# A change to a kernel

A Trainium2 kernel in raw Bass. Each change is traced through the code before it is run; then its result is given, and at the end why.

## The kernel

This version passes the check below. Parts that the changes do not touch are left out, as marked.

~~~python
from contextlib import ExitStack
import numpy as np
import concourse.bass as bass
from concourse import mybir
P = 128
ALU = mybir.AluOpType
ACT = mybir.ActivationFunctionType
F32 = mybir.dt.float32
F32R = mybir.dt.float32r
BF16 = mybir.dt.bfloat16
I32 = mybir.dt.int32
L = 3
EPS = 1e-5
FAR = 65536.0
APART = 1048576.0
EDGES = P - 1
def reach(eng, sem, count):
# ... lines 18 to 24 stand in the diff
    EP = ET * P
    NT = -(-(N + ET) // P)
    assert D == 512 and ET % 2 == 0 and NT > ET and N < 2 ** 15
    edge_units = [(t, t + 1) for t in range(0, ET, 2)]
    plain_units = [tuple(range(t, min(t + 2, NT))) for t in range(ET, NT, 2)]
    UL = len(edge_units) + len(plain_units)
    UNITS = L * UL
# ... lines 32 to 39 left out
    EDGE_AT = [l * UL + ORDER.index(tiles) for l in range(L) for tiles in edge_units]
    class Unit:
        def __init__(self, no):
            self.no = no
            self.exists = 0 <= no < UNITS
            if not self.exists:
                return
            self.l, self.pos = divmod(no, UL)
            self.tiles = ORDER[self.pos]
            self.n = len(self.tiles)
            self.edge = self.tiles[0] < ET
            self.ahead = NT * self.l + AHEAD[self.pos]
            self.upto = self.ahead + self.n
            self.r2, self.r3 = no % 2, no % 3
            self.eno = len(edge_units) * self.l + self.tiles[0] // 2
            self.ring, self.lap = self.pos % OB, self.pos // OB
            self.o_ahead, self.o_upto = self.ahead - NT * (L - 1), self.upto - NT * (L - 1)
# ... lines 57 to 63 left out
    with ExitStack() as ctx:
        def sb(name, shape, dt=F32, where=ctx):
            return where.enter_context(nc.sbuf_tensor(name, shape, dt))
        def sem(name):
            return ctx.enter_context(nc.semaphore(name))
        OB = 6
        wide = [P, KC, D]
        w_hi, w_lo = [None] * (2 * L), [None] * (2 * L)
        for w in range(2, 2 * L):
            w_hi[w], w_lo[w] = sb(f"w_hi{w}", wide, F32R), sb(f"w_lo{w}", wide, F32R)
        stage = sb("stage", wide)
        w_neg = sb("w_neg", [P, KC])
        ident = sb("ident", [P, P])
# ... lines 77 to 91 stand in the diff
        hT_lo = [sb(f"hT_lo{i}", [P, 2, KC, P], F32R) for i in range(2)]
# ... lines 93 to 106 stand in the diff
        same = [sb(f"same{i}", [P, P]) for i in range(2)]
        over = [sb(f"over{i}", [P, P]) for i in range(2)]
        sumT = [sb(f"sumT{i}", [P, KC, P]) for i in range(2)]
        sT_hi = [sb(f"sT_hi{i}", [P, KC, P], F32R) for i in range(2)]
        sT_lo = [sb(f"sT_lo{i}", [P, KC, P], F32R) for i in range(2)]
# ... lines 112 to 121 left out
        is_end = sb("is_end", [P, ET])
        apart = sb("apart", [P, ET])
        offs = sb("offs", [P, ET])
        rank = sb("rank", [P, ET])
# ... lines 126 to 132 left out
        zeros = sb("zeros", [P, ET])
# ... lines 134 to 144 left out
        edge_rows = room[0][:, 0:3 * P].bitcast(I32).rearrange("t (c p) -> t c p", c=3)
        rowf = room[0][:, 3 * P:6 * P].rearrange("t (c p) -> t c p", c=3)
        rows_out = room[0][:, 6 * P:8 * P].rearrange("t (c p) -> t c p", c=2)
        edge_no, first, run = room[1][:, 0:P], room[1][:, P:2 * P], room[1][:, 2 * P:3 * P]
        runs_ahead = sb("runs_ahead", [1, ET + 1])
        ahead_col = sb("ahead_col", [ET, 1])
        TRI, TILE_ROW, PLACE_ROW = 0, P, P + NT + 1
        EDGE_NO, SLOT_NO, DEAD = 2 * P + NT + 1, 2 * P + NT + 1 + ET, 2 * P + 2 * NT + 1 + ET
        tri = const[:, TRI:TRI + P]
# ... lines 154 to 160 left out
        o_sb = [sb(f"o_sb{i}", [P, 2, D]) for i in range(OB)]
        ps_t = ctx.enter_context(nc.psum_tensor("ps_t", [P, 2, D], F32))
        ps_z = [ctx.enter_context(nc.psum_tensor(f"ps_z{i}", [P, 2, D], F32)) for i in range(2)]
# ... lines 164 to 169 stand in the diff
        BATCHES = -(-ET // BATCH)
        KNOWN_SLOT = [EDGE_AT[BATCH // 2 * b] - 4 for b in range(BATCHES)]
        EARLY, HALF = 18, 11
        NODE_SLOT = [2 + t if t < EARLY else EDGE_AT[(t - EARLY) // 2] + 1 + t % 2 for t in range(ET)]
        PLACES = EDGE_AT[1:HALF] + [T + i for T in EDGE_AT[HALF:len(edge_units)] for i in range(3)] + [UL, UL + 1, UL + 2]
        PUT_SLOT = PLACES[:ET]
        COUNT_SLOT = 0
        COUNTS_A_SLOT = 3
        TABLE_SLOT = COUNT_SLOT + 1 + -(-ET // COUNTS_A_SLOT)
# ... lines 179 to 190 stand in the diff
        nodes_found = [sem(f"nodes_found{b}") for b in range(BATCHES)]
        slots_put, src_found, keys_known = sem("slots_put"), sem("src_found"), sem("keys_known")
        nodes_known, table_turned, table_done = sem("nodes_known"), sem("table_turned"), sem("table_done")
        x_in = [[sem(f"x_in{i}_{j}") for j in range(2)] for i in range(3)]
        h_in = [sem(f"h_in{i}") for i in range(3)]
# ... lines 196 to 211 stand in the diff
            def load_weight(w):
                if w == 1:
                    sp.wait_ge(turned, 1)
                if w > 0:
                    sp.wait_ge(w_low, KC * w)
                sp.dma_start(stage[:], wT[w].rearrange("(c p) k -> p c k", p=P)).then_inc(stage_in, 16)
            def spread(vector, count):
                return vector.rearrange("(a d) -> a d", a=1).to_broadcast([count, vector.shape[0]])
            def store_x(u):
                if u.l > 0:
                    return
                for j in range(u.n):
                    sp.wait_ge(x_in[u.r3][j], 16 * (u.no // 3 + 1))
                sp.dma_start(rows(xp_dram, u), hin[u.r3][:, 0:u.n, :]).then_inc(xp_stored[u.r3], 16)
            def load_h(u):
# ... lines 227 to 229 left out
                sp.wait_ge(turned, u.no - 2)
                sp.wait_ge(h_stored[source % 3], 16 * (source // 3 + 1))
                if u.no - 3 < UL:
                    sp.wait_ge(xp_stored[u.r3], 16 * uses(u.r3, 3, UL))
                sp.dma_start(hin[u.r3][:, 0:u.n, :], rows(h_dram[u.l - 1], u)).then_inc(h_in[u.r3], 16)
            def load_rowtab(u):
                if not u.edge:
                    return
                if u.eno == 0:
                    sp.wait_ge(rowtab_stored, 16)
# ... lines 240 to 244 left out
            def store_h(u):
                if u.l == L - 1:
                    return
                sp.wait_ge(h_done, u.no + 1)
                sp.dma_start(rows(h_dram[u.l], u), hout[u.r3][:, 0:u.n, :]).then_inc(h_stored[u.r3], 16)
            def load_residual(u):
                if u.l < L - 1:
                    return
                if u.pos == 0:
                    sp.wait_ge(z_ready, NT)
                    for r in range(3):
                        sp.wait_ge(xp_stored[r], 16 * uses(r, 3, UL))
                for j in range(2):
                    reach(sp, o_put[u.ring][j], 16 * u.lap)
                sp.dma_start(o_sb[u.ring][:, 0:u.n, :], rows(xp_dram, u)).then_inc(xr_in[u.ring], 16)
            sp.dma_start(edge_cols[:], edge_cols_in).then_inc(cols_in, 16)
            sp.dma_start(const[:], const_in).then_inc(const_in_sem, 16)
            sp.dma_start(ident[:], ident_in).then_inc(ident_in_sem, 16)
            load_weight(0)
# ... lines 264 to 273 stand in the diff
                sp.dma_start(shift[:, l, :], spread(b[l], P)).then_inc(affine_in, 16)
            sp.wait_ge(table_done, 1)
# ... lines 276 to 283 stand in the diff
                for w, at in W_SLOT.items():
                    if T == at - 4:
                        load_weight(w)
                if T == TABLE_SLOT + 2:
                    sp.wait_ge(table_done, 3)
                    sp.dma_start(slot_dram[0:P * P, :].rearrange("(t p) c -> t (p c)", p=P),
# ... lines 290 to 292 left out
        def tensor_program(pe):
# ... lines 294 to 305 left out
            def turn(u):
                if u.l == 0:
                    for j in range(u.n):
                        pe.wait_ge(x_in[u.r3][j], 16 * (u.no // 3 + 1))
                else:
                    pe.wait_ge(h_in[u.r3], 16 * (u.no // 3 + 1 - uses(u.r3, 3, UL)))
                reach(pe, low, u.no)
                for j in range(u.n):
                    for k in range(KC):
                        mm = pe.transpose(ps_t[:, j, k * P:(k + 1) * P], hin[u.r3][:, j, k * P:(k + 1) * P], ident[:])
                mm.then_inc(turned, 1)
            def sum_messages(u, j):
# ... lines 318 to 322 left out
                pe.wait_ge(m_in[j], 16 * (u.eno + 1))
                reach(pe, e_carry, 2 * u.eno + j - 1)
                for k in range(KC):
# ... lines 326 to 337 stand in the diff
                    return
                if j == 0:
# ... lines 340 to 353 stand in the diff
                if not u.edge:
                    return
# ... lines 356 to 380 stand in the diff
                    turn(ahead)
                for i in range(ET):
                    if T == COUNT_SLOT + 1 + i // COUNTS_A_SLOT:
# ... lines 384 to 396 left out
                if T == TABLE_SLOT + 1:
                    pe.wait_ge(count_read, 2)
                    turn_table([(0, P), (P, NT)])
        def scalar_program(act):
            def center(w, c):
# ... lines 402 to 409 stand in the diff
                act.wait_ge(w_mean, KC * w + c + 1)
# ... lines 411 to 420 stand in the diff
                act.wait_ge(turned, u.no + 1)
                reach(act, z_ready, Unit(u.no - 2).upto if u.no >= 2 else 0)
                nc.scalar.copy(hT_hi[u.r2][:, 0:u.n].rearrange("p j k n -> p (j k n)"),
                               ps_t[:, 0:u.n, :].rearrange("p j d -> p (j d)")).then_inc(high, 1)
# ... lines 425 to 451 stand in the diff
                act.wait_ge(e_carry, 2 * u.eno + j + 1)
                if u.eno > 0:
                    before = Unit(EDGE_AT[u.eno - 1])
                    act.wait_ge(z_ready, before.ahead + j + 1)
                nc.scalar.copy(sT_hi[j][:], sumT[j][:]).then_inc(e_high, 1)
            def sign_tile(t):
                i = ET + t
                act.wait_ge(counted, i - HB + 1)
# ... lines 460 to 520 stand in the diff
                for t in range(ET):
                    if T == COUNT_SLOT + t // COUNTS_A_SLOT:
                        if t == 0:
                            act.wait_ge(keys_known, 1)
                        sign_tile(t)
                if ahead.exists:
# ... lines 527 to 531 left out
        def gpsimd_program(pool):
            def add_diagonal(w):
                pool.wait_ge(stage_in, 16 * (w + 1))
                pool.wait_ge(ident_in_sem, 16)
                for c in range(KC):
                    diag = stage[:, c, c * P:(c + 1) * P]
                    ins = nc.gpsimd.tensor_tensor(diag, diag, ident[:], ALU.add)
                ins.then_inc(w_diag, 1)
            def gather_x(u):
# ... lines 541 to 546 left out
                for j, t in enumerate(u.tiles):
                    pool.indirect_dma_start(hin[u.r3][:, j, :], None, x,
                                            bass.IndirectOffsetOnAxis(node_get[:, t:t + 1], 0)).then_inc(x_in[u.r3][j], 16)
# ... lines 550 to 557 left out
            def gather_messages(u):
# ... lines 559 to 562 left out
                if u.l > 0 and u.tiles[0] == 0:
                    for r in range(3):
                        pool.wait_ge(h_stored[r], 16 * uses(r, 3, UL * u.l))
                reach(pool, e_summed, 2 * u.eno)
                for j, t in enumerate(u.tiles):
# ... lines 568 to 591 stand in the diff
                for j, t in enumerate(u.tiles):
                    pool.wait_ge(o_done, u.o_ahead + j + 1)
                    pool.indirect_dma_start(out, bass.IndirectOffsetOnAxis(node_put[:, t:t + 1], 0),
                                            o_sb[u.ring][:, j, :], None,
# ... lines 596 to 609 stand in the diff
                    u = Unit(T + ahead)
                    if u.exists:
                        stage_(u)
                for t in range(ET):
                    if T == NODE_SLOT[t]:
# ... lines 615 to 618 left out
                    if T == PUT_SLOT[t]:
                        if t == 0:
                            pool.wait_ge(slot_stored, 32)
                        if t % BATCH == 0:
                            pool.wait_ge(nodes_known, 2 + t // BATCH)
                        pool.indirect_dma_start(slot_dram, bass.IndirectOffsetOnAxis(node_put[:, t:t + 1], 0),
# ... lines 625 to 631 stand in the diff
            for ring in range(OB):
                for j in range(2):
                    pool.wait_ge(o_put[ring][j], 16 * len([p for p in range(ring, UL, OB) if len(ORDER[p]) > j]))
        def vector_program(dve):
            steps = [0, 0]
            def then(ins):
                steps[0] += 1
                ins.then_inc(prep, 1)
                dve.wait_ge(prep, steps[0])
            def then_row(ins):
                steps[1] += 1
                ins.then_inc(row_step, 1)
                dve.wait_ge(row_step, steps[1])
# ... lines 645 to 655 left out
            def split_weight(w, c):
                dve.wait_ge(w_high, KC * w + c + 1)
                nc.vector.scalar_tensor_tensor(w_lo[w][:, c, :], stage[:, c, :], w_neg[:, c:c + 1],
                                               w_hi[w][:, c, :].bitcast(F32), ALU.add, ALU.subtract).then_inc(w_low, 1)
            def find_edge_nodes(b):
                at = slice(BATCH * b, min(BATCH * (b + 1), ET))
                dve.wait_ge(nodes_found[b], 16 * len(range(ET)[at]))
# ... lines 663 to 665 left out
                then(nc.vector.tensor_tensor(offs[:, at], offs[:, at], fcol[:, at], ALU.add))
                then(nc.vector.tensor_scalar(node_get[:, at], offs[:, at], 0.0, float(N - 1), ALU.max, ALU.min))
                nc.vector.tensor_tensor(node_put[:, at], offs[:, at], dead_far[:, at], ALU.add).then_inc(nodes_known, 1)
            def take_low(u):
                dve.wait_ge(high, u.no + 1)
                nc.vector.tensor_tensor(hT_lo[u.r2][:, 0:u.n].rearrange("p j k n -> p (j k n)"),
# ... lines 672 to 695 stand in the diff
                dve.wait_ge(rt_in, 16 * (u.eno + 1))
                reach(dve, e_summed, 2 * u.eno)
                for j, t in enumerate(u.tiles):
                    nc.vector.scalar_tensor_tensor(over[j][:], rowtab[:, j, 0, :], dlast[:, t:t + 1], rowtab[:, j, 1, :],
                                                   ALU.is_equal, ALU.mult)
                    nc.vector.scalar_tensor_tensor(same[j][:], rowtab[:, j, 0, :], dcol[:, t:t + 1], rowtab[:, j, 1, :],
                                                   ALU.is_equal, ALU.mult).then_inc(e_same, 1)
            def carry(u, j):
# ... lines 704 to 706 left out
                if u.tiles[j] == 0:
                    nc.vector.tensor_copy(sumT[j][:].rearrange("p k n -> p (k n)"), ps_s[j][:]).then_inc(e_carry, 1)
# ... lines 709 to 713 left out
                for k in range(KC):
                    ins = nc.vector.scalar_tensor_tensor(sumT[j][:, k, :], over[j][:], sumT[1 - j][:, k, P - 1:P],
                                                         ps_s[j][:, k * P:(k + 1) * P], ALU.mult, ALU.add)
                ins.then_inc(e_carry, 1)
            def take_sum_low(u, j):
# ... lines 719 to 721 left out
                nc.vector.tensor_tensor(sT_lo[j][:], sumT[j][:], sT_hi[j][:].bitcast(F32), ALU.subtract).then_inc(e_low, 1)
            def out_sum(u):
                if u.l < L - 1:
                    return
# ... lines 726 to 739 stand in the diff
            then(nc.vector.tensor_copy(ncol[:], edge_cols[:, 1, :]))
            then(nc.vector.tensor_tensor(is_end[:], dcol[:], ncol[:], ALU.not_equal))
            dve.wait_ge(const_in_sem, 16)
            then(nc.vector.tensor_scalar(apart[:], is_end[:], -APART, APART, ALU.mult, ALU.add))
            then(nc.vector.tensor_copy(tile_row, const[:, TILE_ROW:TILE_ROW + NT + 1]))
# ... lines 745 to 754 stand in the diff
            for i in range(ET):
                split_tile(i)
            then(nc.vector.tensor_scalar(table[:], slot_no, total[:, 0:1], None, ALU.subtract))
            dve.wait_ge(counted, ET)
            then(nc.vector.tensor_tensor(table[:], table[:], count_a, ALU.add))
            steps[0] += 1
            nc.vector.tensor_tensor(table[:], table[:], count_b, ALU.subtract).then_inc(prep, 1)
# ... lines 762 to 771 left out
            nc.vector.tensor_copy(table_int[0:ET, 0, :], ps_s[0][0:ET, 0:P]).then_inc(table_done, 1)
            then(nc.vector.tensor_tensor(key[1][:], dcol[:], apart[:], ALU.add))
            split_key(1)
            then(nc.vector.tensor_scalar(key_hi[1][:], key_hi[1][:], -1.0, -0.5, ALU.mult, ALU.add))
            nc.vector.tensor_scalar(key_lo[1][:], key_lo[1][:], -1.0, 0.5, ALU.mult, ALU.add).then_inc(keys_known, 1)
            dve.wait_ge(rows_in, 16 * 3)
            then_row(nc.vector.tensor_copy(rowf, edge_rows))
            then_row(nc.vector.tensor_tensor(first, rowf[:, 0, :], rowf[:, 1, :], ALU.not_equal))
# ... lines 780 to 789 stand in the diff
            nc.vector.memset(rows_out[:, 1, P - 1:P], 1.0)
# ... lines 791 to 807 stand in the diff
                if u.exists:
                    take_sum_low(u, 0)
                    take_sum_low(u, 1)
# ... lines 811 to 827 stand in the diff
                if T == TABLE_SLOT:
                    then(nc.vector.tensor_scalar(table[:], slot_no, total[:, 0:1], float(-EP // 2), ALU.add, ALU.add))
                    dve.wait_ge(counted, 2 * ET)
                    for part_, scale in ((signs_a[:, 0:NT], -0.25), (signs_a[:, 1:NT + 1], -0.25),
# ... lines 832 to 835 left out
                if T == TABLE_SLOT + 2:
                    dve.wait_ge(table_turned, 2)
                    nc.vector.tensor_copy(table_int[:, 0, :], ps_s[0][:, 0:P]).then_inc(table_done, 1)
                    nc.vector.tensor_copy(table_int[0:NT - P, 1, :], ps_s[0][0:NT - P, P:2 * P]).then_inc(table_done, 1)
# ... lines 840 to 845 left out
def kernel(**inputs):
# ... lines 847 to 850 left out
    def given(name, array):
        array = np.ascontiguousarray(array)
        arrays[f"in_{name}"] = array
        return nc.dram_tensor(f"in_{name}", array.shape, mybir.dt.from_np(array.dtype), kind="ExternalInput").ap()
    x_in, src_in, dst_in = inputs["x"], np.asarray(inputs["src"]), np.asarray(inputs["dst"])
    N, E = x_in.shape[0], src_in.shape[0]
    ET = -(-E // EDGES)
# ... lines 858 to 865 left out
    after = np.append(dst_in[1:], np.int32(-5)).astype(np.int32)
    ahead = np.append(np.int32(-6), dst_in[:-1]).astype(np.int32)
# ... lines 868 to 871 left out
    edge_rows = np.stack([d_row, p_row, tiled(after, -2, -7)], 1)
    number = np.arange(ET * EDGES, dtype=np.float32).reshape(ET, EDGES)
    number = np.concatenate([number, number[:, -1:]], 1)
# ... lines 875 to 878 left out
    const = np.concatenate([np.triu(np.ones((P, P), np.float32), 1), same_row(np.arange(NT + 1)), same_row(np.arange(P)),
                            number.T, np.arange(NT * P, dtype=np.float32).reshape(NT, P).T, dead], 1)
    x = given("x", x_in)
    wT = []
    for l in range(L):
# ... lines 884 to 893 stand in the diff
~~~

## The check

Each version is built for the chip and then run in the instruction-level simulator with its race detector on. The run must end, and the outputs must be finite and agree with the reference within bounds. A version can fail by a data race, a semaphore race, a deadlock, NaN or inf, wrong values, a read of memory that it has not written, or a refusal by the build. The simulator fills memory that was never written with NaN and refuses most reads of bytes that still belong to an earlier tile.

## Change 1, to the kernel above

~~~diff
--- before.py
+++ after.py
@@ -18,7 +18,7 @@
     if count > 0:
         eng.wait_ge(sem, count)
 def build_program(nc, x, wT, bl, g, b, a_prelu, ident_in, const_in, edge_cols_in, edge_last_in, edge_rows_in,
-                  edge_no_in, row_select_in, out):
+                  edge_no_in, out):
     N, D = x.shape
     KC = D // P
     ET = edge_cols_in.shape[2]
@@ -77,15 +77,13 @@
         const = sb("const", [P, const_in.shape[1]])
         gain = sb("gain", [P, L, D])
         shift = sb("shift", [P, L, D])
-        bias_rows = sb("bias_rows", [P, L - 1, D])
-        bias_full = sb("bias_full", [P, D], F32R)
-        bias_raw = sb("bias_raw", [2, D])
+        bias_rows = sb("bias_rows", [P, L, D])
+        nought = sb("nought", [P, D], F32R)
         bias_neg = sb("bias_neg", [P, L])
-        row_select = sb("row_select", [2, 1])
         ones_full = sb("ones_full", [P, P], F32R)
         slope = sb("slope", [P, 1])
-        slope_less = sb("slope_less", [P, 1])
-        minus_half = sb("minus_half", [P, 2])
+        sign = sb("sign", [P, 1])
+        minus_half = sb("minus_half", [P, 4])
         eps = sb("eps", [P, 1])
         hin = [sb(f"hin{i}", [P, 2, D]) for i in range(3)]
         hT_hi = [sb(f"hT_hi{i}", [P, 2, KC, P], F32R) for i in range(2)]
@@ -93,14 +91,11 @@
         y = [sb(f"y{i}", [P, 2, D]) for i in range(2)]
         hout = [sb(f"hout{i}", [P, 2, D]) for i in range(3)]
         junk = [sb(f"junk{i}", [P, D]) for i in range(2)]
-        ssq = [sb(f"ssq{i}", [P, 2]) for i in range(2)]
-        veps = [sb(f"veps{i}", [P, 2]) for i in range(2)]
-        rstd = [sb(f"rstd{i}", [P, 2]) for i in range(2)]
+        ssq = [sb(f"ssq{i}", [P, 4]) for i in range(2)]
+        veps = [sb(f"veps{i}", [P, 4]) for i in range(2)]
+        rstd = [sb(f"rstd{i}", [P, 4]) for i in range(2)]
         osum = [sb(f"osum{i}", [P, 2]) for i in range(OB)]
-        ossq = [sb(f"ossq{i}", [P, 2]) for i in range(OB)]
         oneg = [sb(f"oneg{i}", [P, 2]) for i in range(OB)]
-        oveps = [sb(f"oveps{i}", [P, 2]) for i in range(OB)]
-        orstd = [sb(f"orstd{i}", [P, 2]) for i in range(OB)]
         omove = [sb(f"omove{i}", [P, 2]) for i in range(OB)]
         msg = [sb(f"msg{i}", [P, D]) for i in range(2)]
         rowtab = sb("rowtab", [P, 2, 2, P])
@@ -164,6 +159,8 @@
         ps_s = [ctx.enter_context(nc.psum_tensor(f"ps_s{i}", [P, D], F32)) for i in range(2)]
         count_a, count_b = ps_s[0][:, 0:NT], ps_s[1][:, 0:NT]
         signs_a, signs_b = ps_s[0][:, 0:NT + 1], ps_s[1][:, 0:NT + 1]
+        ends_ahead, ends_in_all = ps_s[0][:, 2 * P:2 * P + ET], ps_s[1][:, 2 * P:2 * P + ET]
+        last_runs, ahead_turned = ps_s[1][0:1, 3 * P:3 * P + ET], ps_s[1][0:ET, 3 * P + ET:3 * P + ET + 1]
         W_SLOT = {1: 3, 2: 24, 3: 32, 4: 40, 5: 48}
         W_DIAG = (2, 4)
         BATCH = 8
@@ -179,12 +176,16 @@
         SRC_AHEAD = 6
         assert all(NODE_SLOT[t] < KNOWN_SLOT[t // BATCH] < PUT_SLOT[t] for t in range(ET)) and TABLE_SLOT + 3 < LEAD - 1 and PUT_SLOT[0] > TABLE_SLOT + 4
         assert len(PUT_SLOT) == ET and PUT_SLOT[-1] + 2 < EDGE_AT[len(edge_units)] - SRC_AHEAD
+        def stats(T):
+            last, old = Unit(T - 1), Unit(T - 4)
+            if old.exists and old.l < L - 1:
+                old = Unit(-1)
+            return last, old, slice(0 if last.exists else 2, 4 if old.exists else 2)
         ident_in_sem, const_in_sem = sem("ident_in_sem"), sem("const_in_sem")
         cols_in, rows_in, affine_in, bias_in = sem("cols_in"), sem("rows_in"), sem("affine_in"), sem("bias_in")
-        stage_in, w_mean, w_high, w_low, w_diag = (
-            sem("stage_in"), sem("w_mean"), sem("w_high"), sem("w_low"), sem("w_diag"))
-        bias_mean, bias_moved, bias_high, bias_done = (
-            sem("bias_mean"), sem("bias_moved"), sem("bias_high"), sem("bias_done"))
+        stage_in, w_mean, w_high, w_low, w_diag, w_signed = (
+            sem("stage_in"), sem("w_mean"), sem("w_high"), sem("w_low"), sem("w_diag"), sem("w_signed"))
+        bias_mean, bias_moved, seeded, filled = sem("bias_mean"), sem("bias_moved"), sem("seeded"), sem("filled")
         ready, prep, small, row_step = sem("ready"), sem("prep"), sem("small"), sem("row_step")
         split_out, counted, count_read = sem("split_out"), sem("counted"), sem("count_read")
         rowtab_stored, node_stored, slot_stored = sem("rowtab_stored"), sem("node_stored"), sem("slot_stored")
@@ -196,16 +197,16 @@
         xp_stored = [sem(f"xp_stored{i}") for i in range(3)]
         h_stored = [sem(f"h_stored{i}") for i in range(3)]
         turned, high, low, z_ready = sem("turned"), sem("high"), sem("low"), sem("z_ready")
-        biased, squared, veps_done, rstd_done = sem("biased"), sem("squared"), sem("veps_done"), sem("rstd_done")
-        gained, shifted, parted, h_done = sem("gained"), sem("shifted"), sem("parted"), sem("h_done")
+        squared, veps_done, rstd_done = sem("squared"), sem("veps_done"), sem("rstd_done")
+        gained, shifted, h_done, affine_signed = sem("gained"), sem("shifted"), sem("h_done"), sem("affine_signed")
         rt_in = sem("rt_in")
         m_in = [sem(f"m_in{j}") for j in range(2)]
         e_same, e_summed, e_carry, e_high, e_low = (
             sem("e_same"), sem("e_summed"), sem("e_carry"), sem("e_high"), sem("e_low"))
         xr_in = [sem(f"xr_in{i}") for i in range(OB)]
         o_put = [[sem(f"o_put{i}_{j}") for j in range(2)] for i in range(OB)]
-        o_summed, o_mean, o_squared, o_veps = sem("o_summed"), sem("o_mean"), sem("o_squared"), sem("o_veps")
-        o_root, o_move, o_done = sem("o_root"), sem("o_move"), sem("o_done")
+        o_summed, o_mean, o_squared = sem("o_summed"), sem("o_mean"), sem("o_squared")
+        o_move, o_done = sem("o_move"), sem("o_done")
         def rows(dram, u):
             return dram[P * u.tiles[0]:P * (u.tiles[0] + u.n), :].rearrange("(j p) d -> p j d", p=P)
         def sync_program(sp):
@@ -264,10 +265,8 @@
             sp.dma_start(edge_rows, edge_rows_in).then_inc(rows_in, 16)
             sp.dma_start(edge_no, edge_no_in).then_inc(rows_in, 16)
             sp.dma_start(dlast[:], spread(edge_last_in, P)).then_inc(rows_in, 16)
-            for l in range(L - 1):
+            for l in range(L):
                 sp.dma_start(bias_rows[:, l, :], spread(bl[l], P)).then_inc(bias_in, 16)
-            sp.dma_start(bias_raw[:], spread(bl[L - 1], 2)).then_inc(bias_in, 16)
-            sp.dma_start(row_select[:], row_select_in).then_inc(bias_in, 16)
             sp.dma_start(slope[:], spread(a_prelu, P)).then_inc(affine_in, 16)
             for l in range(L):
                 sp.dma_start(gain[:, l, :], spread(g[l], P)).then_inc(affine_in, 16)
@@ -276,8 +275,8 @@
             sp.dma_start(node_dram.rearrange("(t p) c -> t (p c)", p=P), table_int[0:ET, 0, :]).then_inc(node_stored, 16)
             sp.wait_ge(row_step, 12)
             sp.dma_start(rowtab_dram, rows_out.rearrange("t c p -> t (c p)")).then_inc(rowtab_stored, 16)
-            for T in range(-5, UNITS + 3):
-                for stage_, ahead in ((store_x, 2), (load_h, 3), (load_residual, -1), (load_rowtab, 5), (store_h, -3)):
+            for T in range(-5, UNITS + 2):
+                for stage_, ahead in ((store_x, 2), (load_h, 3), (load_residual, -1), (load_rowtab, 5), (store_h, -2)):
                     u = Unit(T + ahead)
                     if u.exists:
                         stage_(u)
@@ -326,12 +325,11 @@
                     mm = pe.matmul(ps_s[j][:, k * P:(k + 1) * P], msg[j][:, k * P:(k + 1) * P], same[j][:],
                                    start=True, stop=True)
                 mm.then_inc(e_summed, 1)
-            def mm3(acc, a_hi, a_lo, w, start, stop):
+            def mm3(acc, a_hi, a_lo, w, stop):
                 for k in range(KC):
                     for a, ww in ((a_hi, w_hi[w]), (a_hi, w_lo[w]), (a_lo, w_hi[w])):
-                        mm = pe.matmul(acc, a[:, k, :], ww[:, k, :], start=start,
+                        mm = pe.matmul(acc, a[:, k, :], ww[:, k, :], start=False, skip_group_check=True,
                                        stop=stop and k == KC - 1 and a is a_lo)
-                        start = False
                 return mm
             def product_self(u, j):
                 if j >= u.n:
@@ -340,14 +338,8 @@
                     pe.wait_ge(low, u.no + 1)
                     if u.pos == 0:
                         pe.wait_ge(w_low, KC * (2 * u.l + 1))
-                        if u.l == L - 1:
-                            pe.wait_ge(bias_done, 1)
-                reach(pe, gained, Unit(u.no - 2).ahead + j + 1 if u.no >= 2 else 0)
-                acc = ps_z[u.r2][:, j, :]
-                own_bias = u.l == L - 1
-                if own_bias:
-                    pe.matmul(acc, ones_full[:], bias_full[:], start=True, stop=False)
-                mm = mm3(acc, hT_hi[u.r2][:, j], hT_lo[u.r2][:, j], 2 * u.l, not own_bias, not u.edge)
+                pe.wait_ge(filled, u.ahead + j + 1)
+                mm = mm3(ps_z[u.r2][:, j, :], hT_hi[u.r2][:, j], hT_lo[u.r2][:, j], 2 * u.l, not u.edge)
                 if not u.edge:
                     mm.then_inc(z_ready, 1)
             def product_mean(u, j):
@@ -356,25 +348,29 @@
                 if u.tiles[0] == 0 and j == 0:
                     pe.wait_ge(w_low, KC * (2 * u.l + 2))
                 pe.wait_ge(e_low, 2 * u.eno + j + 1)
-                mm3(ps_z[u.r2][:, j, :], sT_hi[j], sT_lo[j], 2 * u.l + 1, False, True).then_inc(z_ready, 1)
+                mm3(ps_z[u.r2][:, j, :], sT_hi[j], sT_lo[j], 2 * u.l + 1, True).then_inc(z_ready, 1)
             def turn_table(parts):
                 for j, (t0, t1) in enumerate(parts):
                     mm = pe.transpose(ps_s[0][0:t1 - t0, j * P:(j + 1) * P], table[:, t0:t1], ident[:])
                 mm.then_inc(table_turned, 1)
+            pe.wait_ge(ready, 1)
+            for acc in ps_z:
+                for j in range(2):
+                    mm = pe.matmul(acc[:, j, :], ones_full[:], nought[:], start=True, stop=True)
+            mm.then_inc(seeded, 1)
             pe.wait_ge(const_in_sem, 16)
             pe.wait_ge(ident_in_sem, 16)
             pe.wait_ge(prep, 3)
-            pe.matmul(ps_z[0][:, 0, 0:ET], tri, is_end[:], start=True, stop=True)
-            pe.wait_ge(ready, 1)
-            pe.matmul(ps_z[0][:, 1, 0:ET], ones_full[:].bitcast(F32), is_end[:], start=True, stop=True).then_inc(small, 1)
+            pe.matmul(ends_ahead, tri, is_end[:], start=True, stop=True)
+            pe.matmul(ends_in_all, ones_full[:].bitcast(F32), is_end[:], start=True, stop=True).then_inc(small, 1)
             for i in range(ET):
                 count_tile(i)
             pe.wait_ge(count_read, 1)
             turn_table([(0, ET)])
             pe.wait_ge(row_step, 4)
-            pe.transpose(ps_z[1][0:1, 0, 0:ET], run[:, P - 1:P], ident[0:ET, 0:ET]).then_inc(small, 1)
+            pe.transpose(last_runs, run[:, P - 1:P], ident[0:ET, 0:ET]).then_inc(small, 1)
             pe.wait_ge(row_step, 5)
-            pe.transpose(ps_z[1][0:ET, 1, 0:1], runs_ahead[0:1, 0:ET], ident[0:1, 0:1]).then_inc(small, 1)
+            pe.transpose(ahead_turned, runs_ahead[0:1, 0:ET], ident[0:1, 0:1]).then_inc(small, 1)
             for T in range(-1, UNITS):
                 ahead, u = Unit(T + 1), Unit(T)
                 if ahead.exists:
@@ -402,8 +398,7 @@
                 act.wait_ge(stage_in, 16 * (w + 1))
                 if w > 0:
                     act.wait_ge(squared, Unit(W_SLOT[w] + c).ahead)
-                if w in W_DIAG:
-                    act.wait_ge(w_diag, W_DIAG.index(w) + 1)
+                reach(act, w_signed, w - 1)
                 reach(act, w_low, KC * (w - 1) + c + 1)
                 nc.scalar.activation(junk[0][:], stage[:, c, :], ACT.Identity, scale=-1.0 / D,
                                      accum_out=w_neg[:, c:c + 1]).then_inc(w_mean, 1)
@@ -411,10 +406,8 @@
                 nc.scalar.activation(w_hi[w][:, c, :], stage[:, c, :], ACT.Identity,
                                      bias=w_neg[:, c:c + 1]).then_inc(w_high, 1)
             def center_bias(l):
-                rows_ = bias_rows[:, l, :] if l < L - 1 else bias_raw[:]
-                mean = bias_neg[:, l:l + 1] if l < L - 1 else bias_neg[0:2, l:l + 1]
-                nc.scalar.activation(junk[0][:] if l < L - 1 else junk[0][0:2, :], rows_, ACT.Identity, scale=-1.0 / D,
-                                     accum_out=mean).then_inc(bias_mean, 1)
+                rows_, mean = bias_rows[:, l, :], bias_neg[:, l:l + 1]
+                nc.scalar.activation(junk[0][:], rows_, ACT.Identity, scale=-1.0 / D, accum_out=mean).then_inc(bias_mean, 1)
                 act.wait_ge(bias_mean, l + 1)
                 nc.scalar.activation(rows_, rows_, ACT.Identity, bias=mean).then_inc(bias_moved, 1)
             def take_high(u):
@@ -425,27 +418,25 @@
             def square(u, j):
                 if j >= u.n:
                     return
-                if u.l < L - 1:
-                    act.wait_ge(biased, u.ahead + j + 1)
-                else:
-                    act.wait_ge(z_ready, u.ahead + j + 1)
+                act.wait_ge(z_ready, u.ahead + j + 1)
                 reach(act, veps_done, u.no - 1)
                 reach(act, squared, Unit(u.no - 1).ahead + j + 1 if u.no > 0 else 0)
                 nc.scalar.activation(junk[j][:], ps_z[u.r2][:, j, :], ACT.Square,
                                      accum_out=ssq[u.r2][:, j:j + 1]).then_inc(squared, 1)
-            def variance(u):
-                act.wait_ge(squared, u.upto)
-                reach(act, rstd_done, u.no - 1)
-                nc.scalar.activation(veps[u.r2][:, 0:u.n], ssq[u.r2][:, 0:u.n], ACT.Identity, scale=1.0 / D,
+            def variance(T):
+                last, old, at = stats(T)
+                if last.exists:
+                    act.wait_ge(squared, last.upto)
+                if old.exists:
+                    act.wait_ge(o_squared, old.o_upto)
+                reach(act, rstd_done, T - 2)
+                nc.scalar.activation(veps[(T - 1) % 2][:, at], ssq[(T - 1) % 2][:, at], ACT.Identity, scale=1.0 / D,
                                      bias=eps[:, 0:1]).then_inc(veps_done, 1)
-            def part(u):
-                act.wait_ge(shifted, u.no + 1)
-                if u.no - 3 < UL * (L - 1):
-                    reach(act, h_stored[u.r3], 16 * (u.no // 3))
-                else:
-                    act.wait_ge(o_summed, Unit(u.no - 3).o_upto)
-                nc.scalar.activation(hout[u.r3][:, 0:u.n, :], y[u.r2][:, 0:u.n, :], ACT.Relu,
-                                     scale=-1.0).then_inc(parted, 1)
+            def fill(u, j):
+                if j >= u.n:
+                    return
+                reach(act, gained, Unit(u.no - 2).ahead + j + 1 if u.no >= 2 else 0)
+                nc.scalar.copy(ps_z[u.r2][:, j, :], bias_rows[:, u.l, :]).then_inc(filled, 1)
             def take_sum_high(u, j):
                 if not u.edge:
                     return
@@ -460,61 +451,48 @@
                 nc.scalar.activation(tiles_above[i % HB], tile_row, ACT.Sign, bias=key_hi[1][:, t:t + 1])
                 nc.scalar.activation(places_from[i % HB], place_row, ACT.Sign,
                                      bias=key_lo[1][:, t:t + 1]).then_inc(split_out, 1)
-            def out_mean(u):
-                if u.l < L - 1:
-                    return
-                act.wait_ge(o_summed, u.o_upto)
-                nc.scalar.activation(oneg[u.ring][:, 0:u.n], osum[u.ring][:, 0:u.n], ACT.Copy,
-                                     scale=-1.0 / D).then_inc(o_mean, 1)
             def out_square(u, j):
                 if u.l < L - 1 or j >= u.n:
                     return
                 act.wait_ge(o_mean, u.pos + 1)
                 if u.pos == 0:
                     act.wait_ge(w_low, 2 * L * KC)
-                reach(act, o_veps, u.pos - 1)
+                reach(act, veps_done, u.no + 2)
                 nc.scalar.activation(stage[:, 2 * u.r2 + j, :], o_sb[u.ring][:, j, :], ACT.Square, bias=oneg[u.ring][:, j:j + 1],
-                                     accum_out=ossq[u.ring][:, j:j + 1]).then_inc(o_squared, 1)
-            def out_variance(u):
-                if u.l < L - 1:
-                    return
-                act.wait_ge(o_squared, u.o_upto)
-                nc.scalar.activation(oveps[u.ring][:, 0:u.n], ossq[u.ring][:, 0:u.n], ACT.Identity, scale=1.0 / D,
-                                     bias=eps[:, 0:1]).then_inc(o_veps, 1)
+                                     accum_out=ssq[(u.no + 3) % 2][:, 2 + j:3 + j]).then_inc(o_squared, 1)
             def out_norm(u, j):
                 if u.l < L - 1 or j >= u.n:
                     return
                 act.wait_ge(o_move, u.pos + 1)
                 nc.scalar.activation(o_sb[u.ring][:, j, :], o_sb[u.ring][:, j, :], ACT.Identity,
-                                     scale=orstd[u.ring][:, j:j + 1], bias=omove[u.ring][:, j:j + 1]).then_inc(o_done, 1)
+                                     scale=rstd[(u.no + 3) % 2][:, 2 + j:3 + j], bias=omove[u.ring][:, j:j + 1]).then_inc(o_done, 1)
             for c in range(KC):
                 center(0, c)
-            act.wait_ge(bias_in, 16 * (L + 1))
+            act.wait_ge(bias_in, 16 * L)
             for l in range(L):
                 center_bias(l)
             act.wait_ge(bias_moved, L)
-            act.wait_ge(ready, 1)
-            nc.scalar.copy(bias_full[0:2, :], bias_raw[:]).then_inc(bias_high, 1)
-            for T in range(-1, UNITS + 5):
+            act.wait_ge(seeded, 1)
+            for T in range(-1, UNITS + 4):
                 last, ahead, u = Unit(T - 1), Unit(T + 1), Unit(T)
                 if last.exists:
                     square(last, 1)
-                    variance(last)
+                if 0 < T < UNITS + 4:
+                    variance(T)
                 if ahead.exists:
                     take_high(ahead)
-                old = Unit(T - 2)
-                if old.exists:
-                    part(old)
-                old = Unit(T - 5)
+                old = Unit(T - 4)
                 if old.exists:
                     out_norm(old, 0)
                     out_norm(old, 1)
-                old = Unit(T - 4)
+                if ahead.exists:
+                    fill(ahead, 0)
+                old = Unit(T - 3)
                 if old.exists:
-                    out_mean(old)
                     out_square(old, 0)
                     out_square(old, 1)
-                    out_variance(old)
+                if ahead.exists:
+                    fill(ahead, 1)
                 for w, at in W_SLOT.items():
                     if at <= T < at + KC:
                         center(w, T - at)
@@ -568,24 +546,26 @@
                     index = edge_cols[:, 2, t:t + 1] if u.l == 0 else src_slot[:, t:t + 1]
                     pool.indirect_dma_start(msg[j][:], None, x if u.l == 0 else h_dram[u.l - 1],
                                             bass.IndirectOffsetOnAxis(index, 0)).then_inc(m_in[j], 16)
-            def root(u):
-                pool.wait_ge(veps_done, u.no + 1)
-                reach(pool, gained, Unit(u.no - 2).upto if u.no >= 2 else 0)
-                nc.gpsimd.tensor_tensor(rstd[u.r2][:, 0:u.n], veps[u.r2][:, 0:u.n], minus_half[:, 0:u.n],
+            def root(T):
+                last, old, at = stats(T)
+                pool.wait_ge(veps_done, T)
+                before, old_before, _ = stats(T - 2)
+                if before.exists:
+                    pool.wait_ge(gained, before.upto)
+                if old_before.exists:
+                    pool.wait_ge(o_done, old_before.o_upto)
+                nc.gpsimd.tensor_tensor(rstd[(T - 1) % 2][:, at], veps[(T - 1) % 2][:, at], minus_half[:, at],
                                         ALU.pow).then_inc(rstd_done, 1)
+                if old.exists:
+                    pool.wait_ge(rstd_done, T)
+                    nc.gpsimd.tensor_tensor(omove[old.ring][:, 0:old.n], oneg[old.ring][:, 0:old.n],
+                                            rstd[(T - 1) % 2][:, 2:2 + old.n], ALU.mult).then_inc(o_move, 1)
             def add_shift(u):
+                if u.no == 0:
+                    pool.wait_ge(affine_signed, 1)
                 pool.wait_ge(gained, u.upto)
                 moved = shift[:, u.l:u.l + 1, :].to_broadcast([P, u.n, D])
                 nc.gpsimd.tensor_tensor(y[u.r2][:, 0:u.n, :], y[u.r2][:, 0:u.n, :], moved, ALU.add).then_inc(shifted, 1)
-            def out_root(u):
-                if u.l < L - 1:
-                    return
-                pool.wait_ge(o_veps, u.pos + 1)
-                nc.gpsimd.tensor_tensor(orstd[u.ring][:, 0:u.n], oveps[u.ring][:, 0:u.n], minus_half[:, 0:u.n],
-                                        ALU.pow).then_inc(o_root, 1)
-                pool.wait_ge(o_root, u.pos + 1)
-                nc.gpsimd.tensor_tensor(omove[u.ring][:, 0:u.n], oneg[u.ring][:, 0:u.n], orstd[u.ring][:, 0:u.n],
-                                        ALU.mult).then_inc(o_move, 1)
             def put_out(u):
                 if u.l < L - 1:
                     return
@@ -596,14 +576,11 @@
                                             bounds_check=N - 1, oob_is_err=False).then_inc(o_put[u.ring][j], 16)
             pool.wait_ge(nodes_known, 1)
             pool.wait_ge(cols_in, 16)
-            for T in range(-3, UNITS + 7):
+            for T in range(-3, UNITS + 6):
                 last = Unit(T - 1)
-                if last.exists:
-                    root(last)
+                if 0 < T < UNITS + 4:
+                    root(T)
                 old = Unit(T - 5)
-                if old.exists:
-                    out_root(old)
-                old = Unit(T - 6)
                 if old.exists:
                     put_out(old)
                 for stage_, ahead in ((gather_x, 3), (gather_messages, 3), (find_source, SRC_AHEAD)):
@@ -625,7 +602,7 @@
                                                 slot_int[:, t:t + 1], None,
                                                 bounds_check=N - 1, oob_is_err=False).then_inc(slots_put, 16)
                 for w in W_DIAG:
-                    if T == W_SLOT[w] - 1:
+                    if T == W_SLOT[w] - 2:
                         add_diagonal(w)
                 if last.exists:
                     add_shift(last)
@@ -672,24 +649,31 @@
                                         ps_t[:, 0:u.n, :].rearrange("p j d -> p (j d)"),
                                         hT_hi[u.r2][:, 0:u.n].rearrange("p j k n -> p (j k n)").bitcast(F32),
                                         ALU.subtract).then_inc(low, 1)
-            def add_bias(u, j):
-                if u.l == L - 1 or j >= u.n:
-                    return
-                dve.wait_ge(z_ready, u.ahead + j + 1)
-                acc = ps_z[u.r2][:, j, :]
-                nc.vector.tensor_tensor(acc, acc, bias_rows[:, u.l, :], ALU.add).then_inc(biased, 1)
             def normal(u):
                 dve.wait_ge(rstd_done, u.no + 1)
                 reach(dve, h_done, u.no - 1)
                 if u.no == 0:
                     dve.wait_ge(rowtab_stored, 16)
+                    dve.wait_ge(affine_signed, 2)
                 for j in range(u.n):
                     nc.vector.scalar_tensor_tensor(y[u.r2][:, j, :], ps_z[u.r2][:, j, :], rstd[u.r2][:, j:j + 1],
                                                    gain[:, u.l, :], ALU.mult, ALU.mult).then_inc(gained, 1)
+            def sign_affine():
+                then(nc.vector.tensor_scalar(sign[:], slope[:], 1.0, -2.0, ALU.is_gt, ALU.mult))
+                then(nc.vector.tensor_scalar(sign[:], sign[:], 1.0, None, ALU.add))
+                nc.vector.tensor_scalar(shift[:], shift[:], sign[:, 0:1], None, ALU.mult).then_inc(affine_signed, 1)
+                nc.vector.tensor_scalar(gain[:], gain[:], sign[:, 0:1], None, ALU.mult).then_inc(affine_signed, 1)
+            def sign_weight(w):
+                if w in W_DIAG:
+                    dve.wait_ge(w_diag, W_DIAG.index(w) + 1)
+                dve.wait_ge(stage_in, 16 * (w + 1))
+                nc.vector.tensor_scalar(stage[:], stage[:], sign[:, 0:1], None, ALU.mult).then_inc(w_signed, 1)
             def prelu(u):
-                dve.wait_ge(parted, u.no + 1)
-                nc.vector.scalar_tensor_tensor(hout[u.r3][:, 0:u.n, :], hout[u.r3][:, 0:u.n, :], slope_less[:, 0:1],
-                                               y[u.r2][:, 0:u.n, :], ALU.mult, ALU.add).then_inc(h_done, 1)
+                dve.wait_ge(shifted, u.no + 1)
+                if u.no - 3 < UL * (L - 1):
+                    reach(dve, h_stored[u.r3], 16 * (u.no // 3))
+                nc.vector.scalar_tensor_tensor(hout[u.r3][:, 0:u.n, :], y[u.r2][:, 0:u.n, :], slope[:, 0:1],
+                                               y[u.r2][:, 0:u.n, :], ALU.mult, ALU.max).then_inc(h_done, 1)
             def compare(u):
                 if not u.edge:
                     return
@@ -726,14 +710,24 @@
                 dve.wait_ge(xr_in[u.ring], 16 * (u.lap + 1))
                 dve.wait_ge(h_done, u.no + 1)
                 for j in range(u.n):
-                    nc.vector.scalar_tensor_tensor(o_sb[u.ring][:, j, :], hout[u.r3][:, j, :], 1.0, o_sb[u.ring][:, j, :],
+                    nc.vector.scalar_tensor_tensor(o_sb[u.ring][:, j, :], hout[u.r3][:, j, :], sign[:, 0:1], o_sb[u.ring][:, j, :],
                                                    ALU.mult, ALU.add, accum_out=osum[u.ring][:, j:j + 1]).then_inc(o_summed, 1)
+            def out_mean(u):
+                if u.l < L - 1:
+                    return
+                dve.wait_ge(o_summed, u.o_upto)
+                nc.vector.tensor_scalar(oneg[u.ring][:, 0:u.n], osum[u.ring][:, 0:u.n], -1.0 / D, None,
+                                        ALU.mult).then_inc(o_mean, 1)
+            for sums in ssq:
+                nc.vector.memset(sums[:], 1.0)
+            for sums in osum:
+                nc.vector.memset(sums[:], 0.0)
             nc.vector.memset(ones_short[:], 1.0)
             nc.vector.memset(zeros[:], 0.0)
             nc.vector.memset(runs_ahead[:, 0:1], 0.0)
             nc.vector.memset(minus_half[:], -0.5)
             nc.vector.memset(eps[:], EPS)
-            nc.vector.memset(bias_full[:].bitcast(F32), 0.0)
+            nc.vector.memset(nought[:].bitcast(F32), 0.0)
             nc.vector.memset(ones_full[:].bitcast(F32), 1.0).then_inc(ready, 1)
             dve.wait_ge(cols_in, 16)
             then(nc.vector.tensor_copy(dcol[:], edge_cols[:, 0, :]))
@@ -745,10 +739,10 @@
             then(nc.vector.tensor_copy(place_row, const[:, PLACE_ROW:PLACE_ROW + P]))
             dve.wait_ge(ready, 1)
             dve.wait_ge(small, 1)
-            then(nc.vector.tensor_tensor_scan(offs[:], ps_z[0][:, 1, 0:ET], zeros[:], 0.0, ALU.add, ALU.add))
+            then(nc.vector.tensor_tensor_scan(offs[:], ends_in_all, zeros[:], 0.0, ALU.add, ALU.add))
             then(nc.vector.tensor_scalar(total[:], offs[:, ET - 1:ET], float(ET), None, ALU.add))
-            then(nc.vector.tensor_tensor(rank[:], offs[:], ps_z[0][:, 1, 0:ET], ALU.subtract))
-            then(nc.vector.tensor_tensor(rank[:], rank[:], ps_z[0][:, 0, 0:ET], ALU.add))
+            then(nc.vector.tensor_tensor(rank[:], offs[:], ends_in_all, ALU.subtract))
+            then(nc.vector.tensor_tensor(rank[:], rank[:], ends_ahead, ALU.add))
             then(nc.vector.tensor_tensor(fcol[:], dcol[:], rank[:], ALU.subtract))
             then(nc.vector.scalar_tensor_tensor(key[0][:], fcol[:], total[:, 0:1], apart[:], ALU.add, ALU.add))
             split_key(0)
@@ -780,10 +774,10 @@
             then_row(nc.vector.tensor_tensor(first, first, edge_no, ALU.mult))
             then_row(nc.vector.tensor_tensor_scan(run, first, first, 0.0, ALU.max, ALU.max))
             dve.wait_ge(small, 2)
-            then_row(nc.vector.tensor_tensor_scan(runs_ahead[:, 1:ET + 1], ps_z[1][0:1, 0, 0:ET], zeros[0:1, :],
+            then_row(nc.vector.tensor_tensor_scan(runs_ahead[:, 1:ET + 1], last_runs, zeros[0:1, :],
                                                   0.0, ALU.max, ALU.max))
             dve.wait_ge(small, 3)
-            then_row(nc.vector.tensor_copy(ahead_col[:], ps_z[1][0:ET, 1, 0:1]))
+            then_row(nc.vector.tensor_copy(ahead_col[:], ahead_turned))
             then_row(nc.vector.tensor_scalar(run, run, ahead_col[:, 0:1], -1.0, ALU.max, ALU.mult))
             then_row(nc.vector.scalar_tensor_tensor(first, edge_no, 1.0, run, ALU.add, ALU.add))
             then_row(nc.vector.reciprocal(rows_out[:, 1, :], first))
@@ -791,17 +785,11 @@
             then_row(nc.vector.tensor_tensor(run, rowf[:, 0, :], rowf[:, 2, :], ALU.not_equal))
             then_row(nc.vector.scalar_tensor_tensor(first, rowf[:, 0, :], 1.0, run, ALU.add, ALU.mult))
             then_row(nc.vector.tensor_scalar(rows_out[:, 0, :], first, -1.0, None, ALU.add))
-            dve.wait_ge(bias_high, 1)
             dve.wait_ge(affine_in, 16 * (2 * L + 1))
-            nc.vector.tensor_scalar(slope_less[:], slope[:], -1.0, 1.0, ALU.mult, ALU.add)
-            nc.vector.scalar_tensor_tensor(bias_full[0:2, :], bias_full[0:2, :].bitcast(F32), row_select[:],
-                                           bias_raw[:], ALU.mult, ALU.add).then_inc(bias_done, 1)
-            dve.wait_ge(bias_done, 1)
-            for T in range(-1, UNITS + 3):
+            sign_affine()
+            for T in range(-1, UNITS + 2):
                 last, ahead, u = Unit(T - 1), Unit(T + 1), Unit(T)
-                if last.exists:
-                    add_bias(last, 1)
-                old = Unit(T - 3)
+                old = Unit(T - 2)
                 if old.exists:
                     prelu(old)
                     out_sum(old)
@@ -811,17 +799,19 @@
                 if ahead.exists:
                     carry(ahead, 0)
                     take_low(ahead)
+                if old.exists:
+                    out_mean(old)
                 if last.exists:
                     normal(last)
                 if Unit(T + 3).exists:
                     compare(Unit(T + 3))
                 for w, at in W_SLOT.items():
+                    if T == at - 1 and w > 1:
+                        sign_weight(w)
                     if at <= T < at + KC:
                         split_weight(w, T - at)
                 if ahead.exists:
                     carry(ahead, 1)
-                if u.exists:
-                    add_bias(u, 0)
                 for b in range(BATCHES):
                     if T == KNOWN_SLOT[b]:
                         find_edge_nodes(b)
@@ -884,10 +874,9 @@
         for side in ("r", "l"):
             wT.append(given(f"W{side}T{l}", np.asarray(inputs[f"L0_gnn_W{side}{l}"]).T))
     ident = given("ident", np.eye(P, dtype=np.float32))
-    row_select = given("row_select", np.array([[0.0], [-1.0]], np.float32))
     out = nc.dram_tensor("out", x.shape, F32, kind="ExternalOutput").ap()
     build_program(nc, x, wT, per_layer("bl"), per_layer("g"), per_layer("b"), given("a_prelu", inputs["L0_gnn_a_prelu"]),
                   ident, given("const", const), given("edge_cols", edge_cols), given("edge_last", edge_last),
-                  given("edge_rows", edge_rows), given("edge_no", number), row_select, out)
+                  given("edge_rows", edge_rows), given("edge_no", number), out)
     result = run_bass_kernel_spmd(nc, [arrays], core_ids=[0])
     return result.results[0]["out"]
~~~

### Trace

**1. Hunks in order.**
- `row_select` input goes. `bias_rows` grows to L rows, `nought` replaces `bias_full`, `sign` replaces `slope_less`, and `ssq`/`veps`/`rstd` become [P,4].
- The setup counts move from `ps_z` to `ps_s[0/1]`, columns 256 and up.
- `stats(T)` is new, with semaphores `w_signed`, `seeded`, `filled` and `affine_signed`.
- SP's `store_h` moves to -2.
- PE: `mm3` always uses `start=False`, there are seed matmuls, and `filled` replaces the `gained` wait.
- ACT: `fill` is added, `variance(T)` is merged, `part` and `out_mean` leave, and the offsets of the `out_*` stages move.
- Pool: `root(T)` is merged, and `add_diagonal` comes a slot earlier.
- DVE: `sign_affine`, `sign_weight`, a max form of `prelu`, and `out_mean`.

**2. Space.** `bias_rows` adds 2048 bytes per partition and `bias_raw` frees 2048. `nought` equals `bias_full`. The small tiles shrink on balance. Nothing presses here.

**3. Prelu arithmetic.** `sign` is 1 - 2·(slope>1). Gain and shift carry the sign, so for slope>1 y is negated, and max(slope·y, y) gives the negated prelu. `sign_weight` multiplies w>1, whose inputs are h, and w=0,1 read x. The residual uses `sign[:, 0:1]`. The diagonal is added before the sign is applied, through `w_diag`. The values agree.

**4. Accumulation onto a ScalarE seed.** Would matmuls with `start=False` overwrite the bias? The Trainium skill's PSUM page says ScalarE writes neither set nor clear the written bits, and a matmul without the first flag adds where the bit is set. Four seed matmuls with `start=True` set every column of the four `ps_z` banks, 512 fp32 each. No later `start=True` touches `ps_z`, since the setup work moved to `ps_s`. The bias is kept.

**5. Setup in `ps_s`.** `ends_ahead` and `ends_in_all` are read before `key[0]` exists, and the tiles counted are split from that key. The wait inside `count_tile` is left out. `ahead_turned` is read before DVE enters its loop. PE's sign counts start at T=1, after `reach(pe, low, u.no)` in `turn(1)`, whose increment follows that read. Columns reach 3·128+ET+1, within 512 for ET up to 127. The banks are ordered, given that hidden wait.

**6. Memsets.** `ssq` is filled with 1.0 before `ready`; PE waits `ready`, and ACT waits `seeded`. Columns that an absent tile leaves are therefore finite.

**7. Statistics rings.** `variance(T)` is the T-th `veps_done`. At T=1 it reads `ssq[0][:,0:2]`; `square(u)` waits `veps_done` u-1, the last reader of its buffer. `out_square(u)` writes `ssq[(u+3)%2]` and waits u+2, and `variance(u+4)` reads it after `o_squared`. For T=UNITS+1..UNITS+3, `last` is absent and the slice is 2:4, never empty. `root(T)` waits `gained` of T-3 and `o_done` of T-6, from two readers of the old `rstd`; the third, Pool's own `omove` multiply, lies behind the same `o_done` through `o_move`. Both rings hold.

**8. DVE tail.** `prelu(T-2)` waits `shifted`. In the last layer, hout reuse three units on follows `out_mean`'s wait on `o_summed`. `oneg` and `osum` reuse is ordered through `xr_in`, `o_put`, `o_done` and `o_move`. `normal` waits `h_done` u-1 for y. Shift and gain are guarded by `affine_signed` 1 and 2, in one engine's order.

**9. Weights.** For w=2, SP loads at T=20, the diagonal is added at 22, the sign applied at 23, and `center` starts at 24 and waits `w_signed` 1. The next load waits `w_low`.

**10. The moved `gained` wait, ordinary trip.** In ACT's iteration T, `fill(T+1,1)` waits `Unit(T-1).ahead + 2`. With two tiles in T-1 this is the second `normal(T-1)` increment. That needs `rstd_done` T, from `variance(T)` earlier in the same ACT iteration. It progresses.

**11. The same wait after a unit of one tile.** What does `Unit(u.no - 2).ahead + j + 1` mean if unit u-2 has n=1 and u has n=2? With j=1 it is `Unit(u-2).ahead + 2`, equal to `Unit(u-1).ahead + 1`, so it demands the first `gained` of unit u-1. ACT issues `fill(u,1)` at T=u-1. `normal(u-1)` waits `rstd_done` u, from `root(u)`, which waits `veps_done` u, from `variance(u)`, which ACT issues at T=u, after the blocked fill. That is a cycle.

In the old code the same expression sat on PE in `product_self(u,1)`, where `normal(u-1)` needs nothing behind it on PE. That was harmless there.

**12. Does such a unit exist?** `plain_units` uses `min(t + 2, NT)` from even ET, so the last plain unit has one tile exactly when NT is odd. In three layers, two-tile units follow it. N and E are not printed, nor is ORDER. The code asserts `ET % 2 == 0` but no parity for NT, and carries `if j >= u.n: return`, `AHEAD` sums and `len(ORDER[p]) > j`, as a program with a short unit would. NT lies above 128 because `table_int[0:NT - P, ...]` is used. With N a multiple of 256 and ET at most 128, NT is N/128+1, odd. An odd NT is likely but not proven.

**13. Other cycles.** SP's `store_h(T-2)` waits on DVE's iteration T, which needs Pool's T-1. Neither needs SP's T. No further cycle is seen in the printed lines.

**14. Weighing.** Arithmetic, PSUM bits and rings close. The one open fault is `fill(u,1)` after a one-tile unit: if NT is odd it stops ACT on every schedule, in the first layer change at the latest. If NT is even, the version should pass; its riskiest access is then the ScalarE bias under accumulation, closed by the `seeded` matmuls. The forecast is a deadlock.

Verdict before the run: it deadlocks (chance of passing: 38 in 100).

### Result

The version deadlocked.

~~~text
DeadlockException: Deadlock detected!
simulate(): machine quiescent with 31 timeline(s) still parked — deadlock:
  core 0 I-14788: parked on SemWait { wait: SyncWait { sync_type: semaphore, id: 159, ant_name: Some("gained"), wait_mode: sem_ge_imm, wait_value: Some(158), wait_reg: None }, receive_overhead_ns: 8 }
  core 0 I-20153: parked on SemWait { wait: SyncWait { sync_type: semaphore, id: 157, ant_name: Some("veps_done"), wait_mode: sem_ge_imm, wait_value: Some(80), wait_reg: None }, receive_overhead_ns: 8 }
  core 0 I-23820: parked on SemWait { wait: SyncWait { sync_type: semaphore, id: 153, ant_name: Some("high"), wait_mode: sem_ge_imm, wait_value: Some(82), wait_reg: None }, receive_overhead_ns: 7 }
  core 0 I-543: parked on SemWait { wait: SyncWait { sync_type: semaphore, id: 161, ant_name: Some("h_done"), wait_mode: sem_ge_imm, wait_value: Some(80), wait_reg: None }, receive_overhead_ns: 0 }
  core 0 I-5625: parked on SemWait { wait: SyncWait { sync_type: semaphore, id: 115, ant_name: Some("filled"), wait_mode: sem_ge_imm, wait_value: Some(161), wait_reg: None }, receive_overhead_ns: 29 }
[cut]
~~~

## Trying a fix

Step 11 found this: the printed 158 for `gained` fits `fill(u,1)` with u 80 and one-tile unit 78, 156 + 2 where its `upto` is 157. `filled` 161, `veps_done` 80 and `high` 82 are the PE, Pool and DVE waits behind it. The message is cut. Capping at `upto` suffices.

~~~diff
--- before.py
+++ after.py
@@ -436,5 +436,5 @@
                 if j >= u.n:
                     return
-                reach(act, gained, Unit(u.no - 2).ahead + j + 1 if u.no >= 2 else 0)
+                reach(act, gained, min(Unit(u.no - 2).ahead + j + 1, Unit(u.no - 2).upto) if u.no >= 2 else 0)
                 nc.scalar.copy(ps_z[u.r2][:, j, :], bias_rows[:, u.l, :]).then_inc(filled, 1)
             def take_sum_high(u, j):
~~~

For u 80 the wait becomes 157, which `normal(78)` reaches without `variance(80)`. The second bank was last read for unit 76, so the smaller count still covers every reader. The `squared` wait of like form in `square` is met by ACT's own earlier `square(u,0)` and stays. The remaining risk is a race or tail wait in the last layer, which the run had not reached; counts traced there close. Chance of passing: 84 in 100.

The patched version passed the check.

The run confirms the cap at `upto`; the patched version was not run on a chip. It cures the fault: unit 78 has no second tile, and the lower count still covers the last reader of the bank. No order is added and nothing of the change is given up. That `square(u,0)` comes before `square(u,1)` on ACT is likely, since its call is in left-out lines; the `squared` wait there needed no mending.

## Why change 1 failed

`gained` counts tiles across units, so a count past the last tile of unit u-2 belongs to `normal(u-1)`. An engine that issues in order must not wait for an increment that depends on its own later work. This rule comes from the code and the message. In the earlier passing kernel the same expression stood on TensorE in `product_self`, so it did not sit in ScalarE's queue ahead of `variance(u)`. A chip would likely hang too (not run): the Trainium skill's PSUM page gives ScalarE's queue as strict FIFO, and its page on debugging hangs lists unsatisfiable waits.

The trace in hindsight. Step 11 decided it, and holds. It omitted a second cycle through the same fill: VectorE's `take_low(u+1)` stands ahead of `normal(u-1)` and waits for `take_high(u+1)`, which ScalarE issues only after the parked fill. Step 13's "No further cycle is seen in the printed lines" is therefore false, since the printed loops of both engines show it. Step 11's "needs nothing behind it on PE" rests partly on the left-out TensorE loop, and step 5 on the left-out `count_tile` and `split_tile`. Step 12 left the parity of NT open ("likely but not proven"); the result settles that a one-tile unit exists, at number 78. The patched version shows that the rest, including the bias written under accumulation, meets the check.

To carry over. When a slot-reuse wait moves to another engine, evaluate its count for a short unit: a count past the earlier unit's last increment belongs to the next unit, whose work may sit behind the wait on the new queue.
